# A change to a kernel

A Trainium2 kernel in raw Bass. Each change is traced through the code before it is run; then its result is given, and at the end why.

## The inputs

From the reference program:

~~~python
kernel_name = 'mk_seq_preln_d2_jaxref_r8_2c1e12'
~~~

The reference program's inputs, by name, type and shape:

~~~text
L0_attn_x: float32 [8, 1024, 128]
L0_attn_q_w: float32 [128, 128]
L0_attn_k_w: float32 [128, 128]
L0_attn_v_w: float32 [128, 128]
L0_attn_o_w: float32 [128, 128]
L0_attn_cs_w1: float32 [32, 128]
L0_attn_cs_b1: float32 [32]
L0_attn_cs_w2: float32 [16, 32]
L0_attn_cs_b2: float32 [16]
L0_attn_decay_params: float32 [16, 8]
L0_ffn_Wg: float32 [8, 128]
L0_ffn_W1: float32 [8, 352, 128]
L0_ffn_W2: float32 [8, 128, 352]
L0_ffn_W3: float32 [8, 352, 128]
L1_attn_Win: float32 [128, 128]
L1_attn_b_in: float32 [128]
L1_attn_Wg: float32 [128, 128]
L1_attn_bg: float32 [128]
L1_attn_Wout: float32 [128, 128]
L1_attn_bout: float32 [128]
L1_attn_convw: float32 [128, 3]
L1_attn_convb: float32 [128]
L1_attn_A: float32 [128, 16]
L1_attn_Wb: float32 [128, 16]
L1_attn_bb: float32 [16]
L1_attn_Wc: float32 [128, 16]
L1_attn_bc: float32 [16]
L1_attn_Wdt: float32 [128, 128]
L1_attn_bdt: float32 [128]
L1_ffn_gate_w: float32 [8, 128]
L1_ffn_gate_bias: float32 [8]
L1_ffn_w1: float32 [8, 128, 128]
L1_ffn_w3: float32 [8, 128, 128]
L1_ffn_w2: float32 [8, 128, 128]
L1_ffn_sw1: float32 [256, 128]
L1_ffn_sw3: float32 [256, 128]
L1_ffn_sw2: float32 [128, 256]
~~~

## The kernel

This version passes the check below. Parts that the changes do not touch are left out, as marked.

~~~python
from contextlib import ExitStack
import concourse.bass as bass
from concourse import mybir
F32 = mybir.dt.float32
BF16 = mybir.dt.bfloat16
F16 = mybir.dt.float16
U32 = mybir.dt.uint32
ALU = mybir.AluOpType
ACT = mybir.ActivationFunctionType
AX = mybir.AxisListType
P = 128
EPS = 1e-5
FIRST = 16
LAM_MAX = 0.9995
class Signal:
    def __init__(self, sem, per_batch, first=0):
        self.sem = sem
        self.per_batch = per_batch
        self.first = first
    def at(self, batch, n):
        return batch * self.per_batch + (n + self.first)
class BankUses:
    def __init__(self, uses, filled, read):
        self.uses = uses
        self.place = {u[0]: i for i, u in enumerate(uses)}
        assert len(self.place) == len(uses)
        self.filled = Signal(filled, len(uses))
        self.read = {r: Signal(s, sum(u[2] == r for u in uses), first=FIRST) for r, s in read.items()}
    def bank(self, name):
        return self.uses[self.place[name]][1]
    def wait_filled(self, eng, b, name):
        eng.wait_ge(self.filled.sem, self.filled.at(b, self.place[name] + 1))
    def wait_bank_free(self, eng, b, name):
        i = self.place[name]
        before = [u[0] for u in self.uses[:i] if u[1] == self.uses[i][1]]
        if before:
            self.wait_read(eng, b, before[-1])
    def wait_read(self, eng, b, name):
        i = self.place[name]
# ... lines 40 to 42 left out
    def wait_read_before(self, eng, b, name):
        i = self.place[name]
# ... lines 45 to 47 left out
        eng.wait_ge(self.read[reader].sem, self.read[reader].at(b, n))
    def wait_last_read(self, eng, b, bank):
        self.wait_read_before(eng, b, [u[0] for u in self.uses if u[1] == bank][-1])
    def wait_all_read(self, eng, b):
# ... lines 52 to 59 stand in the diff
        self.ssm_in, self.ssm_rates, self.ssm_parts = ssm_in, ssm_rates, ssm_parts
        self.ssm_step, self.ssm_gate, self.ssm_out = ssm_step, ssm_gate, ssm_out
        self.tile, self.mixture_out = tile, mixture_out
def mlp_tiles(experts, rows, shared):
# ... lines 64 to 74 left out
def build(nc, t, out):
    B, T, D = t["x"].shape
    TT = T // P
    HW = 512
    NH = T // HW
    TH = HW // P
    E = t["Wg0"].shape[1]
    HEADS = 16
    EF = D // HEADS
    DH = t["cs1"].shape[1]
    NS = t["A"].shape[1]
    BC = 3 * 2 * NS
    R0 = t["W2_0"].shape[1]
    R1 = t["W2_1"].shape[1]
    SH = t["W1_1"].shape[1] // R1 - E
    TILES = {"B": mlp_tiles(E, R0, 0), "D": mlp_tiles(E, R1, SH)}
    NT = {s: len(TILES[s]) for s in "BD"}
    VK = NH * EF
# ... lines 93 to 99 stand in the diff
            return ctx.enter_context(nc.sbuf_tensor(name, shape, dt))
        def sem(name):
            return ctx.enter_context(nc.semaphore(name))
        def signal(name, per_batch):
            return Signal(sem(name), per_batch)
        banks = [ctx.enter_context(nc.psum_tensor(f"bank{i}", [P, HW], F32)) for i in range(8)]
        Wk, Wq = sb("Wk", [P, D]), sb("Wq", [P, D])
        Wo = sb("Wo", [P, EF, D])
        cs1 = sb("cs1_w", [P, DH])
        cs2 = sb("cs2_w", [DH, P])
        Win, Wz, Wdt, Wout = (sb(n, [P, D]) for n in ("Win_w", "Wz_w", "Wdt_w", "Wout_w"))
        Wbc = sb("Wbc_w", [P, BC])
        SPLIT = {n: t[n].shape[1] for n in ("Wv", "W1_0", "W3_0", "W1_1", "W3_1")}
        Whi = {n: sb(f"{n}_hi", [P, m], F16) for n, m in SPLIT.items()}
        Wlo = {n: sb(f"{n}_lo", [P, m], F16) for n, m in SPLIT.items()}
        W1 = {"B": "W1_0", "D": "W1_1"}
        W3 = {"B": "W3_0", "D": "W3_1"}
        W2 = {s: sb(f"W2_{s}w", [P, NT[s], D]) for s in "BD"}
        Wgate = {"B": sb("Wg_0w", [P, E]), "D": sb("Wg_1w", [P, E])}
        gate_bias = sb("gate_bias", [P, E])
        cols = sb("cols", [P, 10])
        COL = {n: i for i, n in enumerate(("decay", "cs_b2", "cs_b1", "b_in", "bg", "bout", "convb", "bdt", "bbc"))}
# ... lines 122 to 130 stand in the diff
        ident16 = sb("ident16", [P, P], BF16)
        sel_bc = sb("sel_bc", [BC, 2 * NS, P], BF16)
        sel_gate = sb("sel_gate", [3 * E, E, P], BF16)
        expert_no = sb("expert_no", [P, TT, E])
        expert_i = sb("expert_i", [P, TT * E], U32)
        neg_half = sb("neg_half", [P, TT])
        eps_t = sb("eps_t", [P, TT])
# ... lines 138 to 144 stand in the diff
                ("out", "C", B - 1): x1, ("in", "D", B - 1): x1, ("norm", "D", B - 1): x0}
        stats_b = sb("stats_b", [P, TT, 6])
        mv_b, ve_b, rstd_b = sb("mv_b", [P, TT, 2]), sb("ve_b", [P, TT]), sb("rstd_b", [P, TT])
        upad = sb("upad", [P, T + 2])
        xs = sb("xs", [P, T])
        dt = sb("dt", [P, T])
        w = sb("w", [P, T])
        z = sb("z", [P, T])
        y = sb("y", [P, T])
        arena = sb("arena", [P, 10 * T])
        dA = arena[:, 0:4 * T].rearrange("p (r n) -> p r n", n=T)
        dBx = arena[:, 4 * T:6 * T].rearrange("p (r n) -> p r n", n=T)
        hst = arena[:, 6 * T:8 * T].rearrange("p (r n) -> p r n", n=T)
# ... lines 158 to 164 stand in the diff
        sp_abs, sp_log = prod[:, 0, :], prod[:, 1, :]
        bc_f, bc_r = arena[0:BC, 4 * T:5 * T], arena[0:BC, 5 * T:6 * T]
        hid, lam_th, lam, kT, qT = xs[0:DH, :], dt, w, z, y
        kv = arena[:, 4 * T:5 * T].rearrange("p (r n) -> p r n", n=HW)
        xA = arena[:, 5 * T:6 * T].bitcast(F16)
        qs = arena[:, 8 * T:10 * T].rearrange("p (r n) -> p r n", n=HW)
        S = arena[:, 0:EF * HW].rearrange("p (r n) -> p r n", n=HW)
        x_parts = {s: sb(f"x_parts{s}", [P, 2 * T], F16) for s in "BD"}
        x_parts["A"] = xA
        def parts_of(s, b):
            buf = x_parts[{("B", 0): "D", ("D", B - 1): "B"}.get((s, b), s) if isinstance(b, int) else s]
            return buf[:, 0:T], buf[:, T:2 * T]
# ... lines 177 to 180 left out
        XN = {"A": upad[:, 1:T + 1].rearrange("p (j d) -> p j d", d=D), "B": x0,
              "C": xs[:].rearrange("p (j d) -> p j d", d=D), "D": x4}
        def stream(role, s, b):
            usual = {"in": XIN, "out": XOUT, "norm": XN}[role][s]
# ... lines 185 to 199 stand in the diff
        g_idx = sb("g_idx", [P, TT, 8], U32)
        g_idf = sb("g_idf", [P, TT, 2])
        g_mx, g_sum, g_rs, g_den, g_rd = (sb(f"g_{n}", [P, TT]) for n in ("mx", "sum", "rs", "den", "rd"))
        g_parts = sb("g_parts", [P, TT, 3, E], BF16)
        gT = {s: sb(f"gT{s}", [3 * E, T], BF16) for s in "BD"}
        norm_uses = [("lnT0", 5, "act"), ("lnT1", 6, "act")]
        usesA = list(norm_uses)
# ... lines 207 to 215 left out
        usesC = list(norm_uses)
# ... lines 217 to 219 left out
        for s in range(NS + 2):
            for kind, n in (("B", s), ("C", s - 2)):
                if 0 <= n < NS:
# ... lines 223 to 227 left out
        def gate_first(s, k):
            if not 0 <= k < NH * NT[s]:
                return None
            h, i = divmod(k, NT[s])
# ... lines 232 to 234 left out
            return h * E + e
# ... lines 236 to 248 left out
        U = {}
        for s, uses in (("A", usesA), ("B", mixture_uses("B")), ("C", usesC), ("D", mixture_uses("D")),
                        ("PB", usesP), ("PD", usesP)):
            U[s] = BankUses(uses, sem(f"{s}_bank_filled"),
# ... lines 253 to 264 stand in the diff
        veps = {s: signal(f"{s}_var_eps_done", 1) for s in "ABCD"}
        rstd = {s: signal(f"{s}_rstd_done", 1) for s in "ABCD"}
        xn = {s: signal(f"{s}_normalised", TT) for s in "ABCD"}
        xT = {s: signal(f"{s}_norm_f32_moved", NH) for s in "ABD"}
# ... lines 269 to 277 left out
        c_dA, c_scan = signal("C_dA", NS), signal("C_scan", NS)
        c_sum, c_yz = signal("C_sum", NS - 1), signal("C_y_gated", 1)
        GATE_STEPS = {"B": 18, "D": 15}
        g_step = {s: signal(f"{s}_gate_steps", GATE_STEPS[s]) for s in "BD"}
        g_exp, g_done = ({s: signal(f"{s}_gate_{n}", 1) for s in "BD"} for n in ("exp", "parts"))
# ... lines 283 to 285 left out
        def wait_silu_slot(eng, s, b, k, done):
            if k >= RS[s]:
                U[s].wait_read(eng, b, f"b{k - RS[s]}")
                return
            o = OTHER[s]
            last = [j for j in range(NH * NT[o] - RS[o], NH * NT[o]) if j % RS[o] == k % RS[s]]
# ... lines 292 to 297 left out
        def wait_weights(eng, s):
            eng.wait_ge(s_w[s], 16 * N_W[s])
        def half(ap, h):
            return ap[:, h * HW:(h + 1) * HW]
# ... lines 302 to 316 left out
                e.tile(s, b, k, done)
            for h in range(NH):
                e.mixture_out(s, b, h, done)
        def norm_now(e, s, b):
# ... lines 321 to 331 stand in the diff
            n = NH * NT[s]
            first, last = A_FIRST, n - A_TAIL
            units = steady((first, last, VK + LAG), n)
            for k in range(n):
                mixture_step(e, s, b, k, done, before)
                if k == 0:
                    e.norm_transposed("A", a, done)
                if k == 1:
                    e.attention_start(a)
                for u in units.get(k, ()):
                    e.attention_step(a, u, done)
                if ahead and k == DOWN_LAG + NH:
                    e.stats(*ahead)
                if ahead and k == DOWN_LAG + NH + 2:
                    e.norm(*ahead)
                if k == last:
                    for h in range(NH):
                        e.attention_end(a, h)
                if k == last + 1:
                    e.stats(*prep)
                if k == last + 3:
                    e.norm(*prep)
                if k == last + 4:
                    e.norm_transposed(*prep, done)
# ... lines 356 to 358 left out
        def ssm_beside(e, c, s, b, done, prep, before, ahead):
            n = NH * NT[s]
            first, last = C_FIRST, n - C_TAIL[s]
            units = steady((first, last, 3 * (NS + 2)), n)
            for k in range(n):
                mixture_step(e, s, b, k, done, before)
                if k == 0:
                    e.norm_transposed("C", c, done)
                if k == 1:
                    e.ssm_in(c)
                if k == first - 4:
                    e.ssm_rates(c)
# ... lines 371 to 378 left out
                if k == last + 3:
                    e.stats(*prep)
                if k == last + 5:
                    e.norm(*prep)
                if k == last + 6:
                    e.norm_transposed(*prep, done)
                if k == last + 7:
                    e.logits(*prep)
                if ahead and k == last - 4:
                    e.stats(*ahead)
                if ahead and k == last - 2:
                    e.norm(*ahead)
            e.gates(*prep)
        def prepare(e, s, b, done):
            norm_now(e, s, b)
            e.norm_transposed(s, b, done)
            e.logits(s, b)
            e.gates(s, b)
        def counts(**n):
# ... lines 398 to 408 stand in the diff
                ssm_beside(e, i, "B", i + 1, counts(A=i + 2, B=i + 1, C=i, D=i, PB=i + 2, PD=i), ("D", i),
                           ("D", i - 1), ("A", i + 2))
                attention_beside(e, i + 2, "D", i, counts(A=i + 2, B=i + 2, C=i + 1, D=i, PB=i + 2, PD=i + 1),
                                 ("B", i + 2), ("B", i + 1), ("C", i + 1))
# ... lines 413 to 415 left out
            norm_now(e, "C", i + 1)
# ... lines 417 to 421 left out
        def nothing(*_):
# ... lines 423 to 425 left out
        def _(sp):
            xv = t["x"].rearrange("b (j p) d -> b p j d", p=P)
            ov = out.rearrange("b (j p) d -> b p j d", p=P)
            def load_x(b):
# ... lines 430 to 442 stand in the diff
            for j in range(per):
                rows = min(P, R0 - j * P)
                sp.dma_start(w2v[0:rows, :, j, :],
                             t["W2_0"][:, j * P:j * P + rows, :].rearrange("e r d -> r e d")).then_inc(s_w["B"], 16)
            for dst, n in ((Win, "Win"), (Wz, "Wz"), (Wdt, "Wdt"), (Wout, "Wout"), (Wbc, "Wbc"), (convw, "convw"), (A_sb, "A")):
                sp.dma_start(dst[:], t[n]).then_inc(s_w["C"], 16)
            for n in ("b_in", "bg", "bout", "convb", "bdt"):
                sp.dma_start(col[n], t[n]).then_inc(s_w["C"], 16)
            sp.dma_start(col["bbc"][0:BC], t["bbc"]).then_inc(s_w["C"], 16)
            sp.dma_start(Wgate["D"][:], t["Wg1"]).then_inc(s_w["D"], 16)
            sp.dma_start(gate_bias[:], t["gate_bias"]).then_inc(s_w["D"], 16)
            sp.dma_start(W2["D"][:], t["W2_1"].rearrange("e r d -> r e d")).then_inc(s_w["D"], 16)
            def next_x(b):
                sp.wait_ge(xl["B"].sem, xl["B"].at(b, 1))
                U["PB"].wait_filled(sp, b, "logits")
                load_x(b + 1)
            def store_x(b):
                U["D"].wait_read(sp, b, LAST_OUT)
                sp.dma_start(ov[b], x4[:, :, :]).then_inc(x_out.sem, 16)
            next_x(0)
            next_x(1)
            with sp.Fori(0, B - 3) as b:
                store_x(b)
                next_x(b + 2)
            for b in range(B - 3, B):
                store_x(b)
            sp.wait_ge(x_out.sem, x_out.at(B, 0))
        @block.gpsimd
# ... lines 471 to 498 stand in the diff
                pool.wait_ge(veps[s].sem, veps[s].at(b, 1))
                pool.tensor_tensor(rstd_b[:], ve_b[:], neg_half[:], ALU.pow).then_inc(rstd[s].sem, 1)
            def attention_step(b, u, done):
                k = u - 1
# ... lines 503 to 507 left out
                pool.tensor_tensor(qs[:, k % 4, :], half(qT, k // EF), S[:, k % EF, :], ALU.mult).then_inc(a_qs.sem, 1)
            def ssm_gate(b):
                add_state(b, NS - 1)
            def add_state(b, n):
# ... lines 512 to 514 left out
                pool.tensor_tensor(y[:], y[:], prod[:, n % 2, :], ALU.add).then_inc(c_sum.sem, 1)
            def ssm_step(b, u, done):
                s, part = divmod(u, 3)
                if part == 0 and 1 <= s - 3:
                    add_state(b, s - 3)
            def tile(s, b, step, done):
# ... lines 521 to 525 left out
                    return
                q = k // NT[s] * E + e
                U[s].wait_read(pool, b, f"g{q}")
                U[s].wait_read(pool, b, f"a{k}")
# ... lines 530 to 544 stand in the diff
            def filled(s, ins):
                ins.then_inc(U[s].filled.sem, 1)
            def product(bank, weight, c0, c1, s, b, h):
                hi, lo = Whi[weight][:, c0:c1], Wlo[weight][:, c0:c1]
# ... lines 549 to 552 left out
            def norm_transposed(s, b, done):
                u = NORM_U[s]
                wait_banks(pe, ("A", "C", "PB", "PD"), done_now(s, b, done))
                for h in range(NH):
                    bank = fill(u, b, f"lnT{h}")
                    for j in range(TH):
                        pe.wait_ge(xn[s].sem, xn[s].at(b, h * TH + j + 1))
                        last = pe.transpose(bank[:, j * P:(j + 1) * P], stream("norm", s, b)[:, h * TH + j, :], ident[:])
# ... lines 561 to 568 left out
            def transpose_out(s, b, h, acc):
                U[s].wait_read(pe, b, f"{acc}{h}")
                bank = fill(s, b, f"outT{h}")
                for j in range(TH):
                    last = pe.transpose(bank[:, j * P:(j + 1) * P], oT[s][:, h, j * P:(j + 1) * P], ident[:])
# ... lines 574 to 577 left out
            def value(b, k):
                f = k % EF
                filled("A", product(fill("A", b, f"v{k}"), "Wv", f * P, (f + 1) * P, "A", b, k // EF))
            def attention_start(b):
# ... lines 582 to 589 left out
                pe.wait_ge(xl["A"].sem, xl["A"].at(b, 1))
                for k in range(LAG):
                    value(b, k)
            def attention_step(b, u, done):
# ... lines 594 to 606 left out
            def attention_end(b, h):
                transpose_out("A", b, h, "o")
            def ssm_in(b):
# ... lines 610 to 613 left out
            def ssm_rates(b):
# ... lines 615 to 619 left out
            def ssm_step(b, u, done):
                s, part = divmod(u, 3)
# ... lines 622 to 658 left out
            def down_product(s, b, k, done):
# ... lines 660 to 664 left out
                if i == 0:
                    fill(s, b, f"y{h}")
                last = pe.matmul(banks[4][:], W2[s][0:rows, i, :], h_ring[0:rows, k % RH, :],
# ... lines 668 to 670 left out
            def tile(s, b, k, done):
# ... lines 672 to 682 left out
                if k < n:
                    h, i = divmod(k, NT[s])
                    _, _, rows, r0 = TILES[s][i]
                    filled(s, product(fill(s, b, f"a{k}", rows=rows), W1[s], r0, r0 + rows, s, b, h))
# ... lines 687 to 690 left out
                if 0 <= j < n:
                    h, i = divmod(j, NT[s])
                    _, _, rows, r0 = TILES[s][i]
                    filled(s, product(fill(s, b, f"b{j}", rows=rows), W3[s], r0, r0 + rows, s, b, h))
                if k >= DOWN_LAG:
                    down_product(s, b, k - DOWN_LAG, done)
            def mixture_out(s, b, h, done):
                if h == 0:
                    for u in ("A", "C", "PB", "PD"):
# ... lines 700 to 705 stand in the diff
                mixture_out=mixture_out, logits=logits, gates=nothing), pe)
        @block.scalar
# ... lines 708 to 721 stand in the diff
                return banks[U[s].bank(name)][0:rows, :]
            def norm_transposed(s, b, done):
                u = NORM_U[s]
                for h in range(NH):
# ... lines 726 to 731 left out
            def attention_start(b):
                for h in range(NH):
                    U["A"].wait_filled(act, b, f"cs{h}")
                    read("A", act.activation(half(hid, h), bank("A", f"cs{h}", DH), ACT.Tanh, bias=col["cs_b1"][0:DH]))
                for h in range(NH):
                    U["A"].wait_filled(act, b, f"k{h}")
                    read("A", act.activation(half(kT, h), bank("A", f"k{h}"), ACT.Copy, scale=down["Wv"]))
# ... lines 739 to 741 left out
                for h in range(NH):
                    U["A"].wait_filled(act, b, f"lam{h}")
                    ins = act.activation(half(lam_th, h), bank("A", f"lam{h}"), ACT.Tanh, bias=half_b2[:], scale=0.5)
                    read("A", ins)
            def attention_step(b, u, done):
# ... lines 747 to 751 left out
            def attention_end(b, h):
                if h == 0:
                    attention_step(b, VK + LAG, None)
            def ssm_in(b):
                for h in range(NH):
                    U["C"].wait_filled(act, b, f"u{h}")
                    read("C", act.activation(upad[:, 1 + h * HW:1 + (h + 1) * HW], bank("C", f"u{h}"), ACT.Identity,
# ... lines 759 to 762 left out
            def ssm_rates(b):
                act.wait_ge(c_conv.sem, c_conv.at(b, 3))
                act.activation(xs[:], conv[:], ACT.Silu).then_inc(c_xs.sem, 1)
                for h in range(NH):
                    U["C"].wait_filled(act, b, f"dt{h}")
                    act.activation(half(sp_abs, h), bank("C", f"dt{h}"), ACT.Abs, bias=col["bdt"]).then_inc(c_sp.sem, 1)
# ... lines 769 to 774 left out
                act.activation(sp_abs, sp_abs, ACT.Exp, scale=-1.0).then_inc(c_sp.sem, 1)
                act.wait_ge(c_sp.sem, c_sp.at(b, NH + 1))
                act.activation(sp_log, sp_abs, ACT.Ln, bias=1.0).then_inc(c_sp.sem, 1)
            def ssm_parts(b):
                act.wait_ge(c_r.sem, c_r.at(b, 1))
                for dst, rows, s in ((bc_parts, slice(2 * NS, 4 * NS), c_midc), (bc_mid, slice(4 * NS, 6 * NS), c_mid)):
                    act.copy(dst[rows, :], bc_r[rows, :]).then_inc(s.sem, 1)
            def decay(b, n):
                if n >= 4:
                    act.wait_ge(c_scan.sem, c_scan.at(b, n - 3))
                act.activation(dA[:, n % 4, :], dt[:], ACT.Exp, scale=A_sb[:, n:n + 1]).then_inc(c_dA.sem, 1)
            def ssm_step(b, u, done):
                s, part = divmod(u, 3)
                if u == 0:
                    act.wait_ge(c_dt.sem, c_dt.at(b, 1))
                    decay(b, 0)
                    decay(b, 1)
                elif part == 0 and s % 2 == 1 and s + 1 < NS:
                    decay(b, s + 1)
                    decay(b, s + 2)
            def ssm_out(b):
                for h in range(NH):
                    U["C"].wait_filled(act, b, f"o{h}")
                    read("C", act.activation(oT["C"][:, h, :], bank("C", f"o{h}"), ACT.Identity, bias=col["bout"]))
# ... lines 799 to 802 left out
            def gate_rows(s, b, q, done):
                if q >= RG:
                    k = max(k for k in range(NH * NT[s]) if gate_first(s, k) == q - RG + 1) - 1
# ... lines 806 to 810 left out
                read(s, act.copy(g_ring[:, q % RG, :], bank(s, f"g{q}")))
            def tile(s, b, k, done):
                if k == GATE_LAG:
                    U[s].wait_filled(act, b, "gT")
                    read(s, act.copy(gT[s][:], banks[U[s].bank("gT")].bitcast(BF16)[0:3 * E, :]))
# ... lines 816 to 818 left out
                if k < NH * NT[s]:
# ... lines 820 to 822 left out
                    read(s, act.activation(s_ring[0:rows, k % RS[s], :], bank(s, f"a{k}", rows), ACT.Silu,
                                           scale=down[W1[s]][0:rows]))
                h, i = divmod(k - DOWN_LAG, NT[s])
                if h >= 0 and i == NT[s] - 1:
# ... lines 827 to 832 stand in the diff
                mixture_out=nothing, logits=nothing, gates=gates), act)
        @block.vector
# ... lines 835 to 869 stand in the diff
                return banks[U[s].bank(name)][0:rows, :]
            BEFORE = {"B": "A", "C": "B", "D": "C"}
            def row_stats(s, b):
                x = stream("in", s, b)
# ... lines 874 to 877 left out
                for j in range(TT):
                    dve.bn_stats(stats_b[:, j, :], x[:, j, :]).then_inc(stats[s].sem, 1)
                for j in range(TT):
                    dve.wait_ge(stats[s].sem, stats[s].at(b, j + 1))
                    dve.sem_inc(s_turn_dve, 1)
                    dve.bn_aggr(mv_b[:, j, :], stats_b[:, j, :]).then_inc(mv[s].sem, 1)
            def norm(s, b):
                x = stream("in", s, b)
                if stream("norm", s, b) is x4:
                    dve.wait_ge(x_out.sem, x_out.at(b, 0))
                dve.wait_ge(mv[s].sem, mv[s].at(b, TT))
                dve.wait_ge(rstd[s].sem, rstd[s].at(b, 1))
                for j in range(TT):
                    dve.tensor_scalar(stream("norm", s, b)[:, j, :], x[:, j, :], mv_b[:, j, 0:1], rstd_b[:, j:j + 1],
                                      ALU.subtract, ALU.mult).then_inc(xn[s].sem, 1)
            def norm_transposed(s, b, done):
                if s != "C":
                    U[NORM_U[s]].wait_read(dve, b, f"lnT{NH - 1}")
                    dve.tensor_tensor(x_lo(s, b), normT(s, b), x_hi(s, b), ALU.subtract).then_inc(xl[s].sem, 1)
            def add_residual(s, b, h):
                U[s].wait_filled(dve, b, f"outT{h}")
                js = slice(h * TH, (h + 1) * TH)
                read(s, dve.tensor_tensor(stream("out", s, b)[:, js, :].rearrange("p j d -> p (j d)"),
                                          bank(s, f"outT{h}"),
                                          stream("in", s, b)[:, js, :].rearrange("p j d -> p (j d)"), ALU.add))
# ... lines 903 to 906 left out
                read("A", dve.tensor_tensor(kv[:, k % 2, :], bank("A", f"v{k}"), half(kT, k // EF), ALU.mult))
            def attention_start(b):
                for h in range(NH):
                    U["A"].wait_read(dve, b, f"lam{h}")
                    dve.tensor_scalar(half(lam, h), half(lam_th, h), lam_mul[:], lam_add[:],
                                      ALU.mult, ALU.add).then_inc(a_lin.sem, 1)
# ... lines 913 to 917 left out
            def attention_step(b, k, done):
# ... lines 919 to 927 left out
                dve.tensor_tensor_scan(S[:, f, :], half(lam, h), kv[:, k % 2, :],
                                       0.0 if h == 0 else S[:, f, HW - 1:HW], ALU.mult,
                                       ALU.add).then_inc(a_scan.sem, 1)
            def attention_end(b, h):
                add_residual("A", b, h)
            def ssm_in(b):
                U["C"].wait_read(dve, b, f"u{NH - 1}")
                dve.tensor_scalar(conv[:], upad[:, 1:T + 1], convw[:, 1:2], col["convb"], ALU.mult,
                                  ALU.add).then_inc(c_conv.sem, 1)
                for i in (0, 2):
                    dve.wait_ge(c_conv.sem, c_conv.at(b, 1 + i // 2))
                    dve.scalar_tensor_tensor(out=conv[:], in0=upad[:, i:T + i], scalar=convw[:, i:i + 1], in1=conv[:],
                                             op0=ALU.mult, op1=ALU.add).then_inc(c_conv.sem, 1)
            def ssm_rates(b):
                for h in range(NH):
                    dve.wait_ge(c_sp.sem, c_sp.at(b, h + 1))
                    read("C", dve.tensor_scalar(half(dt, h), bank("C", f"dt{h}"), col["bdt"], 0.0, ALU.add, ALU.max))
            def ssm_parts(b):
                dve.wait_ge(c_hi.sem, c_hi.at(b, 1))
                dve.tensor_tensor(bc_r, bc_f, bc_parts[:], ALU.subtract).then_inc(c_r.sem, 1)
                dve.wait_ge(c_sp.sem, c_sp.at(b, NH + 2))
                U["C"].wait_read(dve, b, f"dt{NH - 1}")
                dve.tensor_tensor(dt[:], dt[:], sp_log, ALU.add).then_inc(c_dt.sem, 1)
                dve.wait_ge(c_mid.sem, c_mid.at(b, 1))
                dve.tensor_tensor(bc_parts[4 * NS:6 * NS, :], bc_r[4 * NS:6 * NS, :], bc_mid[4 * NS:6 * NS, :],
                                  ALU.subtract).then_inc(c_lo.sem, 1)
                dve.wait_ge(c_dt.sem, c_dt.at(b, 1))
                dve.tensor_tensor(w[:], dt[:], xs[:], ALU.mult).then_inc(c_w.sem, 1)
            def ssm_step(b, u, done):
                s, part = divmod(u, 3)
# ... lines 958 to 965 left out
                        read("C", dve.tensor_tensor(half(dBx[:, s % 2, :], h), bank("C", f"B{s}_{h}"), half(w, h),
                                                    ALU.mult))
                if part == 1 and 0 <= s - 1 < NS:
# ... lines 969 to 973 left out
                    dve.tensor_tensor_scan(hst[:, n % 2, :], dA[:, n % 4, :], dBx[:, n % 2, :], 0.0, ALU.mult,
                                           ALU.add).then_inc(c_scan.sem, 1)
                if part == 2 and 0 <= s - 2:
# ... lines 977 to 980 left out
                    dst = y if n == 0 else prod[:, n % 2, :]
                    for h in range(NH):
                        U["C"].wait_filled(dve, b, f"C{n}_{h}")
                        read("C", dve.tensor_tensor(half(dst, h), bank("C", f"C{n}_{h}"), half(hst[:, n % 2, :], h),
                                                    ALU.mult))
            def ssm_gate(b):
                dve.wait_ge(c_sum.sem, c_sum.at(b, NS - 1))
                U["C"].wait_read(dve, b, f"z{NH - 1}")
                dve.tensor_tensor(w[:], y[:], z[:], ALU.mult).then_inc(c_yz.sem, 1)
# ... lines 990 to 992 left out
            def gates(s, b):
# ... lines 994 to 1013 left out
                dve.sem_inc(s_turn_dve, 1)
                for j in range(TT):
                    ins = dve.max(g_top[:, j, :], pick[:, j, :])
                step(ins)
                dve.sem_inc(s_turn_dve, 1)
                for j in range(TT):
# ... lines 1020 to 1022 left out
                step(dve.tensor_tensor(g_m[:], expert_no[:], bc(g_idf[:, :, 0]), ALU.is_equal))
                step(dve.tensor_tensor(g_r1[:], expert_no[:], bc(g_idf[:, :, 1]), ALU.is_equal))
                step(dve.tensor_tensor(g_m[:], g_m[:], g_r1[:], ALU.add))
                step(dve.tensor_tensor(g_ms[:], g_m[:], g_sc[:], ALU.mult))
                if s == "B":
                    step(dve.tensor_reduce(g_den[:], g_ms[:], AX.X, ALU.add))
                    step(dve.tensor_scalar(g_den[:], g_den[:], 1e-20, None, ALU.add))
                    step(dve.reciprocal(g_rd[:], g_den[:]))
                    step(dve.tensor_tensor(g_ms[:], g_ms[:], bc(g_rd[:]), ALU.mult))
                step(dve.tensor_copy(g_parts[:, :, 0, :], g_ms[:]))
                step(dve.tensor_tensor(g_r1[:], g_ms[:], g_parts[:, :, 0, :], ALU.subtract))
                step(dve.tensor_copy(g_parts[:, :, 1, :], g_r1[:]))
                dve.tensor_tensor(g_parts[:, :, 2, :], g_r1[:], g_parts[:, :, 1, :], ALU.subtract).then_inc(g_done[s].sem, 1)
                assert count[0] == GATE_STEPS[s], count
            def tile(s, b, step, done):
# ... lines 1038 to 1046 left out
                read(s, dve.scalar_tensor_tensor(out=h_ring[0:rows, k % RH, :], in0=bank(s, f"b{k}", rows),
                                                 scalar=down[W3[s]][0:rows], in1=s_ring[0:rows, k % RS[s], :],
                                                 op0=ALU.mult, op1=ALU.mult))
            def mixture_out(s, b, h, done):
                if s == "D":
# ... lines 1052 to 1057 stand in the diff
                mixture_out=mixture_out, logits=nothing, gates=gates), dve)
def kernel(**inputs):
    import numpy as np
    import concourse.bacc as bacc
    from concourse import mybir as mb
    from concourse.bass_utils import run_bass_kernel_spmd
    i = {k: np.asarray(v) for k, v in inputs.items()}
    H, EF = 16, 8
    D = 128
    def column(v):
        return v.reshape(-1, 1)
    def rows(v):
        return v.reshape(-1, v.shape[-1]).T
    bc = np.concatenate([i["L1_attn_Wb"], i["L1_attn_Wc"]], axis=1)
    bbc = np.concatenate([i["L1_attn_bb"], i["L1_attn_bc"]])
    v_t = i["L0_attn_v_w"].T.reshape(D, H, EF)
    o_t = i["L0_attn_o_w"].T.reshape(H, EF, D)
    t = {
        "x": i["L0_attn_x"],
        "Wk": i["L0_attn_k_w"].T, "Wq": i["L0_attn_q_w"].T,
        "Wv": np.repeat(v_t.transpose(0, 2, 1), EF, axis=2).reshape(D, -1),
        "Wo": np.repeat(o_t, EF, axis=0),
        "cs1": i["L0_attn_cs_w1"].T, "cs2": np.repeat(i["L0_attn_cs_w2"].T, EF, axis=1),
        "cs_b1": column(i["L0_attn_cs_b1"]), "cs_b2": column(np.repeat(i["L0_attn_cs_b2"], EF)),
        "decay": column(i["L0_attn_decay_params"]),
        "Wg0": i["L0_ffn_Wg"].T, "W1_0": rows(i["L0_ffn_W1"]), "W3_0": rows(i["L0_ffn_W3"]),
# ... lines 1084 to 1089 left out
        "Wg1": i["L1_ffn_gate_w"].T, "gate_bias": np.repeat(i["L1_ffn_gate_bias"].reshape(1, -1), D, axis=0),
        "W1_1": np.concatenate([rows(i["L1_ffn_w1"]), i["L1_ffn_sw1"].T], axis=1),
        "W3_1": np.concatenate([rows(i["L1_ffn_w3"]), i["L1_ffn_sw3"].T], axis=1),
        "W2_1": np.concatenate([i["L1_ffn_w2"].transpose(0, 2, 1), i["L1_ffn_sw2"].T.reshape(2, D, D)], axis=0),
# ... lines 1094 to 1104 left out
~~~

## The check

Each version is built for the chip and then run in the instruction-level simulator with its race detector on. The run must end, and the outputs must be finite and agree with the reference within bounds. A version can fail by a data race, a semaphore race, a deadlock, NaN or inf, wrong values, a read of memory that it has not written, or a refusal by the build. The simulator fills memory that was never written with NaN and refuses most reads of bytes that still belong to an earlier tile. The race detector takes semaphore waits and drains, with what follows from them, as order. Queue order serves between TensorE's matmuls and transposes, except in the row-tile case below; on another engine it does not order a compute instruction's write after an earlier compute instruction's read, whatever the distance. It also counts as data races, when nothing orders them, two engines on one PSUM bank and 32-partition quadrant, reads included; two matmuls from different row tiles of one tiling mode into one bank and quadrant; and two Pool instructions in which different Q7 cores both read or both write the same 16 partitions, the cores being counted from each operand's start partition. A wait on an engine's compute instruction covers its earlier compute instructions. Most reads of SBUF or PSUM bytes last written under another tensor's name are refused, padding included.

## Change 1, to the kernel above

~~~diff
--- before.py
+++ after.py
@@ -52,8 +52,10 @@
         for s in self.read.values():
             eng.wait_ge(s.sem, s.at(b, 0))
 class Steps:
-    def __init__(self, stats, norm, norm_transposed, attention_start, attention_step, attention_end, ssm_in, ssm_rates,
+    def __init__(self, start, weights_peak, weights_scale, weights_split, loaded, stats, norm, norm_transposed, attention_start, attention_step, attention_end, ssm_in, ssm_rates,
                  ssm_parts, ssm_step, ssm_gate, ssm_out, tile, mixture_out, logits, gates):
+        self.start, self.weights_peak, self.weights_scale = start, weights_peak, weights_scale
+        self.weights_split, self.loaded = weights_split, loaded
         self.stats, self.norm, self.norm_transposed, self.logits, self.gates = stats, norm, norm_transposed, logits, gates
         self.attention_start, self.attention_step = attention_start, attention_step
         self.attention_end = attention_end
@@ -93,7 +95,7 @@
     LAG = 2
     GATE_LAG, SECOND_LAG, DOWN_LAG = 2, 3, 5
     A_FIRST, A_TAIL = 5, 7
-    C_FIRST, C_TAIL = 8, {"B": 9, "D": 8}
+    C_FIRST, C_TAIL = 9, {"B": 9, "D": 8}
     ctx = ExitStack()
     with ctx:
         def sb(name, shape, dt=F32):
@@ -122,9 +124,10 @@
         col = {n: cols[:, i:i + 1] for n, i in COL.items()}
         convw = sb("convw_w", [P, 3])
         A_sb = sb("A_w", [P, NS])
-        wmax, wmin, wabs, wtop = (sb(n, [P, len(SPLIT)]) for n in ("wmax", "wmin", "wabs", "wtop"))
+        wpeak, wfloor, wtop = (sb(n, [P, len(SPLIT)]) for n in ("wpeak", "wfloor", "wtop"))
         wexp, wscale, winv = (sb(n, [P, len(SPLIT)], U32) for n in ("wexp", "wscale", "winv"))
         place = {n: i for i, n in enumerate(SPLIT)}
+        GROUPS = (slice(0, 1), slice(1, len(SPLIT)))
         up = {n: wscale[:, i:i + 1].bitcast(F32) for n, i in place.items()}
         down = {n: winv[:, i:i + 1].bitcast(F32) for n, i in place.items()}
         ident = sb("ident", [P, P])
@@ -138,7 +141,9 @@
         tb = sb("tanh_base", [P, 1])
         lam_mul, lam_add = sb("lam_mul", [P, 1]), sb("lam_add", [P, 1])
         half_b2 = sb("half_b2", [P, 1])
-        x0, x1, x2, x3, x4 = (sb(f"x{i}", [P, TT, D]) for i in range(5))
+        x0, x3, x4 = (sb(f"x{i}", [P, TT, D]) for i in (0, 3, 4))
+        x12 = sb("x12", [P, 2 * TT, D])
+        x1, x2 = x12[:, 0:TT, :], x12[:, TT:2 * TT, :]
         XIN = {"A": x0, "B": x1, "C": x2, "D": x3}
         XOUT = {"A": x1, "B": x2, "C": x3, "D": x4}
         ENDS = {("out", "A", 0): x3, ("in", "B", 0): x3,
@@ -158,7 +163,14 @@
         prod = arena[:, 8 * T:10 * T].rearrange("p (r n) -> p r n", n=T)
         bc_parts = sb("bc_parts", [BC, T], BF16)
         bc_mid = sb("bc_mid", [BC, T], BF16)
-        oT_mix = sb("oT_mix", [P, NH, HW])
+        RS = {"B": 6, "D": 5}
+        RG, RH = 3, 4
+        slots = max(RS.values())
+        mix_arena = sb("mix_arena", [P, slots + RH + RG + NH, HW])
+        s_ring = mix_arena[:, 0:slots, :]
+        h_ring = mix_arena[:, slots:slots + RH, :]
+        g_ring = mix_arena[:, slots + RH:slots + RH + RG, :]
+        oT_mix = mix_arena[:, slots + RH + RG:, :]
         oT = {"A": arena[:, 6 * T:7 * T].rearrange("p (r n) -> p r n", n=HW)}
         oT.update({"C": oT["A"], "B": oT_mix, "D": oT_mix})
         conv = y
@@ -185,15 +197,13 @@
             return ENDS.get((role, s, b), usual) if isinstance(b, int) else usual
         def normT(s, b):
             return stream("norm", s, b)[:, :, :].rearrange("p j d -> p (j d)")
-        at, stage = 0, {}
-        for n, m in SPLIT.items():
-            stage[n] = arena[:, at:at + m]
-            at += m
-        RS = {"B": 6, "D": 5}
-        RG, RH = 3, 4
-        s_ring = sb("s_ring", [P, max(RS.values()), HW])
-        h_ring = sb("h_ring", [P, RH, HW])
-        g_ring = sb("g_ring", [P, RG, HW])
+        flat = mix_arena[:, :, :].rearrange("p r n -> p (r n)")
+        stage = {"Wv": x4[:, :, :].rearrange("p j d -> p (j d)"),
+                 "W3_1": x12[:, :, :].rearrange("p j d -> p (j d)")[:, 0:SPLIT["W3_1"]]}
+        at = 0
+        for n in ("W1_0", "W3_0", "W1_1"):
+            stage[n] = flat[:, at:at + SPLIT[n]]
+            at += SPLIT[n]
         g_lg, g_e, g_sc, g_sel, g_m, g_ms, g_r1 = (sb(f"g_{n}", [P, TT, E]) for n in
                                                    ("lg", "e", "sc", "sel", "m", "ms", "r1"))
         g_top = sb("g_top", [P, TT, 8])
@@ -253,12 +263,13 @@
                             {"act": sem(f"{s}_bank_read_act"), "dve": sem(f"{s}_bank_read_dve")})
         NORM_U = {"A": "A", "B": "PB", "C": "C", "D": "PD"}
         s_w = {n: sem(f"loaded_weights_{n}") for n in "ABCD"}
-        s_st = sem("staged_weights")
-        s_cons, s_cons0 = sem("constants_ready"), sem("zeros_ready")
+        s_st = {n: sem(f"staged_{n}") for n in SPLIT}
+        s_cons, s_cons0, s_ident = sem("constants_ready"), sem("zeros_ready"), sem("ident_ready")
         s_turn_dve, s_turn_pool = sem("dve_wait_passed"), sem("pool_wait_passed")
         s_base, s_lamc = sem("tanh_decay_ready"), sem("decay_scalars_ready")
-        s_wm, s_wt, s_ws, s_hi, s_lo = (sem(n) for n in ("weight_maxima", "weight_max_of_all", "weight_scales",
-                                                         "weight_hi_parts", "weight_lo_parts"))
+        s_wm, s_wf, s_wt, s_ws, s_hi, s_lo = (sem(n) for n in (
+            "weight_maxima", "weight_floors", "weight_max_of_all", "weight_scales", "weight_hi_parts",
+            "weight_lo_parts"))
         x_in, x_out = signal("x_loaded", 16), Signal(sem("x_stored"), 16, first=16)
         stats = {s: signal(f"{s}_stats_done", TT) for s in "ABCD"}
         mv = {s: signal(f"{s}_mean_var_done", TT) for s in "ABCD"}
@@ -321,11 +332,25 @@
             e.stats(s, b)
             e.norm(s, b)
         def attention_alone(e, a, done):
-            norm_now(e, "A", a)
+            e.start()
+            e.weights_peak("Wv")
+            e.stats("A", a)
+            e.weights_scale(0)
+            e.norm("A", a)
+            e.weights_split("Wv")
+            e.loaded("A")
             e.norm_transposed("A", a, done)
             e.attention_start(a)
+            mixtures = list(SPLIT)[1:]
             for u in range(VK + LAG):
                 e.attention_step(a, u, done)
+                if u < len(mixtures):
+                    e.weights_peak(mixtures[u])
+                if u == len(mixtures) + 1:
+                    e.weights_scale(1)
+                i, odd = divmod(u - len(mixtures) - 3, 2)
+                if not odd and 0 <= i < len(mixtures):
+                    e.weights_split(mixtures[i])
             for h in range(NH):
                 e.attention_end(a, h)
         def attention_beside(e, a, s, b, done, prep, before, ahead):
@@ -398,11 +423,14 @@
             return n
         def program(e, eng):
             attention_alone(e, 0, counts(A=0, C=0, PB=0, PD=0, B=0, D=0))
+            e.loaded("B")
             prepare(e, "B", 0, counts(A=1, C=0, PB=0, PD=0))
             norm_now(e, "A", 1)
             attention_beside(e, 1, "B", 0, counts(A=1, B=0, C=0, D=0, PB=1, PD=0), ("B", 1), None, None)
             mixture_rest(e, "B", 0, counts(A=2, B=0, C=0, D=0, PB=2, PD=0))
+            e.loaded("C")
             norm_now(e, "C", 0)
+            e.loaded("D")
             ssm_beside(e, 0, "B", 1, counts(A=2, B=1, C=0, D=0, PB=2, PD=0), ("D", 0), None, ("A", 2))
             attention_beside(e, 2, "D", 0, counts(A=2, B=2, C=1, D=0, PB=2, PD=1), ("B", 2), ("B", 1), ("C", 1))
             with eng.Fori(1, B - 2) as i:
@@ -430,13 +458,17 @@
                 sp.dma_start(x0[:, :, :], xv[b]).then_inc(x_in.sem, 16)
             sp.sem_inc(x_out.sem, x_out.first)
             load_x(0)
-            for n in SPLIT:
-                sp.dma_start(stage[n], t[n]).then_inc(s_st, 16)
-            for dst, n in ((Wk, "Wk"), (Wq, "Wq"), (cs1, "cs1"), (cs2, "cs2"), (Wo, "Wo")):
+            def load_stage(*names):
+                for n in names:
+                    sp.dma_start(stage[n], t[n]).then_inc(s_st[n], 16)
+            load_stage("Wv")
+            for dst, n in ((cs1, "cs1"), (Wk, "Wk"), (Wq, "Wq"), (cs2, "cs2")):
                 sp.dma_start(dst[:], t[n]).then_inc(s_w["A"], 16)
             for n in ("decay", "cs_b2"):
                 sp.dma_start(col[n], t[n]).then_inc(s_w["A"], 16)
             sp.dma_start(col["cs_b1"][0:DH], t["cs_b1"]).then_inc(s_w["A"], 16)
+            sp.dma_start(Wo[:], t["Wo"]).then_inc(s_w["A"], 16)
+            load_stage("W1_0", "W3_0", "W1_1", "W3_1")
             sp.dma_start(Wgate["B"][:], t["Wg0"]).then_inc(s_w["B"], 16)
             per = -(-R0 // P)
             w2v = W2["B"][:, :, :].rearrange("p (e j) d -> p e j d", j=per)
@@ -471,28 +503,36 @@
         def _(pool):
             for s in "BD":
                 pool.sem_inc(m_sg[s].sem, 1)
-            zeroed = (ident, ident16, sel_bc, sel_gate)
-            for m in zeroed:
-                pool.memset(m[:], 0.0).then_inc(s_cons0, 1)
+            pool.memset(ident[:], 0.0).then_inc(s_cons0, 1)
             pool.memset(neg_half[:], -0.5)
             pool.memset(eps_t[:], EPS)
-            pool.memset(upad[:, 0:1], 0.0)
-            pool.memset(upad[:, T + 1:T + 2], 0.0)
-            pool.iota(expert_i[:], pattern=[[0, TT], [1, E]], base=0, channel_multiplier=0).then_inc(s_cons0, 1)
-            pool.wait_ge(s_cons0, len(zeroed) + 1)
-            pool.tensor_copy(expert_no[:, :, :].rearrange("p a b -> p (a b)"), expert_i[:]).then_inc(s_cons, 1)
-            for m in (ident, ident16):
-                pool.affine_select(out=m[:], in_=m[:], compare_op=ALU.not_equal, fill=1.0, base=0,
+            pool.wait_ge(s_cons0, 1)
+            pool.affine_select(out=ident[:], in_=ident[:], compare_op=ALU.not_equal, fill=1.0, base=0,
+                               pattern=[[-1, P]], channel_multiplier=1).then_inc(s_ident, 1)
+            def loaded(s):
+                if s != "A":
+                    return
+                zeroed = (ident16, sel_bc, sel_gate)
+                for m in zeroed:
+                    pool.memset(m[:], 0.0).then_inc(s_cons0, 1)
+                pool.memset(upad[:, 0:1], 0.0)
+                pool.memset(upad[:, T + 1:T + 2], 0.0)
+                pool.iota(expert_i[:], pattern=[[0, TT], [1, E]], base=0, channel_multiplier=0).then_inc(s_cons0, 1)
+                pool.wait_ge(s_cons0, len(zeroed) + 2)
+                pool.tensor_copy(expert_no[:, :, :].rearrange("p a b -> p (a b)"), expert_i[:]).then_inc(s_cons, 1)
+                pool.affine_select(out=ident16[:], in_=ident16[:], compare_op=ALU.not_equal, fill=1.0, base=0,
                                    pattern=[[-1, P]], channel_multiplier=1).then_inc(s_cons, 1)
-            done = 0
-            for m, rows in ((sel_bc, 2 * NS), (sel_gate, E)):
-                for part in range(3):
-                    pool.affine_select(out=m[:], in_=m[:], compare_op=ALU.not_equal, fill=1.0, base=-part * rows,
-                                       pattern=[[-1, rows], [0, P]], channel_multiplier=1).then_inc(s_cons, 1)
-                    done += 1
-                    pool.wait_ge(s_cons, 3 + done)
-            pool.wait_ge(s_wm, 2 * len(SPLIT) + 2)
-            pool.partition_all_reduce(wtop[:], wabs[:], P, bass.bass_isa.ReduceOp.max).then_inc(s_wt, 1)
+                done = 0
+                for m, rows in ((sel_bc, 2 * NS), (sel_gate, E)):
+                    for part in range(3):
+                        pool.affine_select(out=m[:], in_=m[:], compare_op=ALU.not_equal, fill=1.0, base=-part * rows,
+                                           pattern=[[-1, rows], [0, P]], channel_multiplier=1).then_inc(s_cons, 1)
+                        done += 1
+                        pool.wait_ge(s_cons, 2 + done)
+            def weights_scale(g):
+                pool.wait_ge(s_wf, g + 1)
+                pool.partition_all_reduce(wtop[:, GROUPS[g]], wfloor[:, GROUPS[g]], P,
+                                          bass.bass_isa.ReduceOp.max).then_inc(s_wt, 1)
             def inverse_deviation(s, b):
                 pool.wait_ge(mv[s].sem, mv[s].at(b, TT))
                 pool.tensor_tensor(ve_b[:], mv_b[:, :, 1], eps_t[:], ALU.add).then_inc(veps[s].sem, 1)
@@ -530,15 +570,21 @@
                 slot = s_ring[0:rows, k % RS[s], :]
                 pool.tensor_tensor(slot, slot, g_ring[0:rows, q % RG, :], ALU.mult).then_inc(m_sg[s].sem, 1)
             program(Steps(
+                start=nothing, weights_peak=nothing, weights_scale=weights_scale, weights_split=nothing, loaded=loaded,
                 stats=inverse_deviation, norm=nothing, norm_transposed=nothing, attention_start=nothing, attention_step=attention_step,
                 attention_end=nothing, ssm_in=nothing, ssm_rates=nothing, ssm_parts=nothing, ssm_step=ssm_step,
                 ssm_gate=ssm_gate, ssm_out=nothing, tile=tile, mixture_out=nothing, logits=nothing, gates=nothing), pool)
         @block.tensor
         def _(pe):
-            pe.wait_ge(s_cons, 9)
-            for s in "ABCD":
+            def loaded(s):
                 wait_weights(pe, s)
-            pe.wait_ge(s_lo, len(SPLIT))
+                if s == "A":
+                    pe.wait_ge(s_ident, 1)
+                if s == "B":
+                    pe.wait_ge(s_cons, 8)
+                parts = {"A": "Wv", "B": "W3_0", "D": "W3_1"}
+                if s in parts:
+                    pe.wait_ge(s_lo, place[parts[s]] + 1)
             def fill(s, b, name, cols=HW, rows=P):
                 U[s].wait_bank_free(pe, b, name)
                 return banks[U[s].bank(name)][0:rows, 0:cols]
@@ -700,6 +746,7 @@
                         U[u].wait_all_read(pe, done[u])
                 transpose_out(s, b, h, "y")
             program(Steps(
+                start=nothing, weights_peak=nothing, weights_scale=nothing, weights_split=nothing, loaded=loaded,
                 stats=nothing, norm=nothing, norm_transposed=norm_transposed, attention_start=attention_start,
                 attention_step=attention_step, attention_end=attention_end, ssm_in=ssm_in, ssm_rates=ssm_rates,
                 ssm_parts=nothing, ssm_step=ssm_step, ssm_gate=nothing, ssm_out=ssm_out, tile=tile,
@@ -708,14 +755,17 @@
         def _(act):
             for s in U:
                 act.sem_inc(U[s].read["act"].sem, FIRST)
-            for s in "AC":
-                wait_weights(act, s)
-            act.activation(tb[:], col["decay"], ACT.Tanh, scale=0.5).then_inc(s_base, 1)
-            act.mul(half_b2[:], col["cs_b2"], 0.5).then_inc(s_base, 1)
-            act.wait_ge(s_base, 2)
-            act.wait_ge(s_ws, 5)
-            for n in SPLIT:
+            def start():
+                wait_weights(act, "A")
+                act.activation(tb[:], col["decay"], ACT.Tanh, scale=0.5).then_inc(s_base, 1)
+                act.mul(half_b2[:], col["cs_b2"], 0.5).then_inc(s_base, 1)
+                act.wait_ge(s_base, 2)
+            def weights_split(n):
+                act.wait_ge(s_ws, 3 if n == "Wv" else 6)
                 act.activation(Whi[n][:], stage[n], ACT.Copy, scale=up[n]).then_inc(s_hi, 1)
+            def loaded(s):
+                if s == "C":
+                    wait_weights(act, s)
             def read(s, ins):
                 ins.then_inc(U[s].read["act"].sem, 1)
             def bank(s, name, rows=P):
@@ -827,6 +877,7 @@
                     U[s].wait_filled(act, b, f"y{h}")
                     read(s, act.copy(oT[s][:, h, :], bank(s, f"y{h}")))
             program(Steps(
+                start=start, weights_peak=nothing, weights_scale=nothing, weights_split=weights_split, loaded=loaded,
                 stats=nothing, norm=nothing, norm_transposed=norm_transposed, attention_start=attention_start,
                 attention_step=attention_step, attention_end=attention_end, ssm_in=ssm_in, ssm_rates=ssm_rates,
                 ssm_parts=ssm_parts, ssm_step=ssm_step, ssm_gate=nothing, ssm_out=ssm_out, tile=tile,
@@ -835,35 +886,38 @@
         def _(dve):
             for s in U:
                 dve.sem_inc(U[s].read["dve"].sem, FIRST)
-            for s in "ACD":
-                wait_weights(dve, s)
-            dve.wait_ge(s_cons, 9)
-            dve.wait_ge(s_base, 2)
-            dve.tensor_scalar(lam_mul[:], tb[:], 0.05, 0.05, ALU.mult, ALU.add).then_inc(s_lamc, 1)
-            dve.tensor_scalar(lam_add[:], tb[:], 0.55, 0.55, ALU.mult, ALU.add).then_inc(s_lamc, 1)
-            dve.wait_ge(s_st, 16 * len(SPLIT))
-            for i, n in enumerate(SPLIT):
-                dve.tensor_reduce(wmax[:, i:i + 1], stage[n], AX.X, ALU.max).then_inc(s_wm, 1)
-                dve.tensor_reduce(wmin[:, i:i + 1], stage[n], AX.X, ALU.min).then_inc(s_wm, 1)
-            dve.wait_ge(s_wm, 2 * len(SPLIT))
-            dve.scalar_tensor_tensor(out=wabs[:], in0=wmin[:], scalar=-1.0, in1=wmax[:], op0=ALU.mult,
-                                     op1=ALU.max).then_inc(s_wm, 1)
-            dve.wait_ge(s_wm, 2 * len(SPLIT) + 1)
-            dve.tensor_scalar(wabs[:], wabs[:], 1e-30, None, ALU.max).then_inc(s_wm, 1)
-            dve.wait_ge(s_wt, 1)
-            dve.tensor_scalar(wexp[:], wtop[:].bitcast(U32), 0x7F800000, None, ALU.bitwise_and).then_inc(s_ws, 1)
-            dve.wait_ge(s_ws, 1)
-            TOP = 12
-            dve.tensor_scalar(wscale[:], wexp[:], -1.0, float((254 + TOP) << 23), ALU.mult, ALU.add).then_inc(s_ws, 1)
-            dve.tensor_scalar(winv[:], wexp[:], float(TOP << 23), None, ALU.subtract).then_inc(s_ws, 1)
-            dve.wait_ge(s_ws, 3)
-            dve.wait_ge(s_lamc, 2)
-            dve.sem_inc(s_ws, 2)
-            for i, n in enumerate(SPLIT):
-                dve.wait_ge(s_hi, i + 1)
+            def weights_peak(n):
+                i = place[n]
+                dve.wait_ge(s_st[n], 16)
+                dve.tensor_reduce(wpeak[:, i:i + 1], stage[n], AX.X, ALU.max,
+                                  apply_absolute_value=True).then_inc(s_wm, 1)
+            def weights_scale(g):
+                TOP = 12
+                own = GROUPS[g]
+                dve.wait_ge(s_wm, own.stop)
+                dve.tensor_scalar(wfloor[:, own], wpeak[:, own], 1e-30, None, ALU.max).then_inc(s_wf, 1)
+                dve.wait_ge(s_wt, g + 1)
+                dve.tensor_scalar(wexp[:, own], wtop[:, own].bitcast(U32), 0x7F800000, None,
+                                  ALU.bitwise_and).then_inc(s_ws, 1)
+                dve.wait_ge(s_ws, 3 * g + 1)
+                dve.tensor_scalar(wscale[:, own], wexp[:, own], -1.0, float((254 + TOP) << 23), ALU.mult,
+                                  ALU.add).then_inc(s_ws, 1)
+                dve.tensor_scalar(winv[:, own], wexp[:, own], float(TOP << 23), None, ALU.subtract).then_inc(s_ws, 1)
+                dve.wait_ge(s_ws, 3 * g + 3)
+            def weights_split(n):
+                dve.wait_ge(s_hi, place[n] + 1)
                 dve.scalar_tensor_tensor(out=Wlo[n][:], in0=stage[n], scalar=up[n], in1=Whi[n][:], op0=ALU.mult,
                                          op1=ALU.subtract).then_inc(s_lo, 1)
-            dve.wait_ge(s_lo, len(SPLIT))
+            def loaded(s):
+                wait_weights(dve, s)
+                if s == "A":
+                    dve.wait_ge(s_base, 2)
+                    dve.tensor_scalar(lam_mul[:], tb[:], 0.05, 0.05, ALU.mult, ALU.add).then_inc(s_lamc, 1)
+                    dve.tensor_scalar(lam_add[:], tb[:], 0.55, 0.55, ALU.mult, ALU.add).then_inc(s_lamc, 1)
+                    dve.wait_ge(s_lamc, 2)
+                if s == "B":
+                    dve.wait_ge(s_cons, 8)
+                    dve.wait_ge(s_lo, len(SPLIT))
             def read(s, ins):
                 ins.then_inc(U[s].read["dve"].sem, 1)
             def bank(s, name, rows=P):
@@ -1052,6 +1106,8 @@
                     dve.wait_ge(x_out.sem, x_out.at(b, 0))
                 add_residual(s, b, h)
             program(Steps(
+                start=nothing, weights_peak=weights_peak, weights_scale=weights_scale, weights_split=weights_split,
+                loaded=loaded,
                 stats=row_stats, norm=norm, norm_transposed=norm_transposed, attention_start=attention_start,
                 attention_step=attention_step, attention_end=attention_end, ssm_in=ssm_in, ssm_rates=ssm_rates,
                 ssm_parts=ssm_parts, ssm_step=ssm_step, ssm_gate=ssm_gate, ssm_out=ssm_out, tile=tile,
~~~

### Trace

1. Hunks in order.
 - `Steps` gains start, weights_peak, weights_scale, weights_split and loaded.
 - `C_FIRST` goes 8 to 9. wmax/wmin/wabs become wpeak/wfloor, and `GROUPS` is added.
 - x1 and x2 become halves of `x12`. s_ring, h_ring, g_ring and oT_mix become slices of `mix_arena`.
 - Stages move from arena to x4 (Wv), x12 (W3_1) and mix_arena (W1_0, W3_0, W1_1).
 - `s_st` becomes one semaphore per weight; `s_ident` and `s_wf` are new.
 - `attention_alone` interleaves the weight work, and `program` calls `loaded("B"/"C"/"D")`.
 - SP reorders its loads. Pool keeps three memsets and one select up front; the other constants go to `loaded("A")`.
 - PE, ACT and DVE waits move into `loaded` and `start`.

2. Shapes. kv has two HW slots in T and qs four in 2T, so T = 1024, NH = 2. Wv has EF*128 = 1024 columns and x4 has TT*D = 1024: it fits. mix_arena is (6+4+3+2)*512 = 7680 floats. W1_0, W3_0 and W1_1 depend on E and R0; that sum is not formed here. SBUF growth is about nil, because the rings only change names.

3. Weight scale counts. `weights_peak` increments s_wm once each: 1 after Wv, 5 after W3_1. `own.stop` is 1 and 5. s_wf gives 1 and 2, and Pool waits `g + 1`. s_wt gives 1 and 2. s_ws gives 1,2,3 and then 4,5,6; DVE waits 3g+1 and 3g+3, ACT waits 3 or 6. The wtop slices are disjoint per group. All match.

4. Interleave. mixtures has 4 names. u = 0..3 peak, u = 5 scale, u = 7, 9, 11, 13 split, out of 18 units. Can this cycle? At u = 5 DVE waits for Pool's reduce, which Pool issues after its own attention_step(5), fed by earlier scans. At u = 7 DVE waits s_hi, which ACT posts after its step 7, fed by PE and earlier reads. SP issues the stage loads with no wait in front. No cycle shows in the printed lines.

5. Could stage bytes be overwritten while still read? The first ring writes by ACT follow PE fills of batch 0 of B. Those use inputs DVE normalises after `loaded("B")`, where `dve.wait_ge(s_lo, len(SPLIT))` stands. DVE reached each s_lo after s_hi, so ACT's stage reads are covered too. Gate rows in g_ring follow DVE's gates, later still. x1 and x2 are written by DVE's residual adds after the same wait; ("out","A",0) is x3. x4 is first rewritten for D. These close.

6. Constants. s_cons0: ident 1, three zeroed, iota: 5 = `len(zeroed) + 2`. s_cons: copy 1, ident16 1, six selects: 8. The inner waits `2 + done` are right, and PE and DVE wait 8 at "B". PE waits s_ident before its first transpose. The upad edges are memset before s_cons posts, and DVE waits 8 before any conv.

7. Removed waits on weights. PE waits A with s_lo 1, B with s_lo 3, C, then D with s_lo 5, each ahead of the matching products. ACT waits A in start and C before the SSM biases. DVE waits all four. `lam_mul` and `lam_add` are written after s_base 2 and waited with s_lamc 2. half_b2 is covered by s_base 2.

8. neg_half and eps_t. Pool now issues:
 - `memset(ident).then_inc(s_cons0, 1)`
 - `memset(neg_half[:], -0.5)`
 - `memset(eps_t[:], EPS)`
 - `wait_ge(s_cons0, 1)`
 - affine_select posting s_ident.

 The wait at 1 is met by ident's memset, which precedes the other two, so it covers neither of them. The old kernel waited `len(zeroed) + 1` = 5, reached only by iota behind both memsets, so they were covered. That wait has now moved into `loaded("A")`.

9. When is eps_t first read? The order in `attention_alone` is start, weights_peak, `e.stats("A", a)`, weights_scale(0), norm, weights_split, `e.loaded("A")`. Pool's stats is inverse_deviation: `wait_ge(mv[s].sem, ...)` and then `tensor_tensor(ve_b[:], mv_b[:, :, 1], eps_t[:], ALU.add)`. So eps_t is read before `loaded("A")`.

10. Does the mv wait bring order from Pool? mv is posted by DVE's bn_aggr. Before it DVE does weights_peak("Wv"), waiting s_st from SP's DMA, then the bn_stats. DVE's old `wait_ge(s_cons, 9)`, which would have carried Pool's memsets over, is removed; the new s_cons wait comes at "B". row_stats has left-out lines 874-877, which could hold another wait. The only post covering the eps_t memset by then is s_ident, and in the printed lines only PE waits for it. PE's first work for lnT comes after DVE's norm, so it cannot feed mv. Nothing printed orders the memset before the read.

11. Is queue order enough? The Trainium skill's GPSIMD Engine Reference says consecutive Pool instructions are no barrier between cores, though here each core reads its own 16 partitions, so real silicon would likely deliver the value. The check, however, takes waits and drains as order and names queue order as serving on TensorE. The kernel's own habit is a semaphore even for distant same-engine reads, as with s_base 2 for half_b2. An unwaited read after write on Pool, one affine_select apart, fits a data race.

12. neg_half. The pow lies behind another Pool step. Between the ve_b add and the pow, one line is hidden in the diff context but `wait_ge(veps[s].sem, ...)` is printed. That wait on a later Pool instruction covers the neg_half memset. Only eps_t is exposed.

13. Remaining places. tensor_reduce with apply_absolute_value works on fp32 in SBUF, and the bitwise and on U32 is unchanged. `stream(...) is x4` still compares the same object. C_FIRST 9 puts ssm_rates at k = 5; lines 371-378 are left out, but a shift by one tile changes no count.

14. Weighing. Counts, aliases and progress all close. The one open place is the eps_t memset against Pool's first `ve_b` add, present on every schedule and met very early. The remaining doubt is whether the detector flags a Pool read after a Pool write at that distance, and what lines 874-877 hold. The forecast is a data race on eps_t.

Verdict before the run: it fails with a data race (chance of passing: 40 in 100).

### Result

The version failed with a data race.

~~~text
RaceCondition: Single-core race (core 0)
READ(eps_t) without proper synchronization with prior op WRITE(eps_t) which is Pool instruction #7, but this READ is only synchronized with Pool instructions through #5.
Prior Instruction I-138 :  PL Memset out=[dt.float32@eps_t_set:[[8, 128], [1, 8]]] mode=Const constant=925353388 
Current Instruction I-144 :  PL TensorTensor wait:S[A_mean_var_done]>=8 out=[dt.float32@ve_b_set:[[8, 128], [1, 8]]] in=[dt.float32@mv_b_set+1:[[16, 128], [2, 8]], dt.float32@eps_t_set:[[8, 128], [1, 8]]] op=AluOpType.add  update:S[A_var_eps_done]++1
~~~

## Trying a fix

Steps 8 to 10 found this fault: the ident memset satisfies `pool.wait_ge(s_cons0, 1)`, while the later eps_t memset (Pool #7, I-138) stays beyond the synchronized #5 when the add I-144 reads it. The counted memset must come last; neg_half is then covered directly too.

~~~diff
--- before.py
+++ after.py
@@ -504,7 +504,7 @@
             for s in "BD":
                 pool.sem_inc(m_sg[s].sem, 1)
-            pool.memset(ident[:], 0.0).then_inc(s_cons0, 1)
             pool.memset(neg_half[:], -0.5)
             pool.memset(eps_t[:], EPS)
+            pool.memset(ident[:], 0.0).then_inc(s_cons0, 1)
             pool.wait_ge(s_cons0, 1)
             pool.affine_select(out=ident[:], in_=ident[:], compare_op=ALU.not_equal, fill=1.0, base=0,
~~~

A wait on a compute instruction covers its engine's earlier compute instructions, so the existing wait at 1 now covers both constants before any statistic is read. No count, tile or wait value changes: s_cons0 still reaches 5 in `loaded("A")`. The remaining risk is a second fault behind this early one, in the new stages that alias x4, x12 and mix_arena or in left-out lines. The printed waits close those, so a pass is expected. Chance of passing: 80 in 100.

The patched version passed the check.

The pass confirms that the existing wait at 1 orders the `eps_t` memset before the `ve_b` add once the counted memset stands last. The patch cures the fault: the wait now stands for completion of all three memsets, and no count changes. It gives up only ident's place ahead of the two small memsets. No printed line shows another place to mend. The patched version was not run on a chip.

## Why change 1 failed

The deciding rule, that Pool queue order does not count as order for this read, comes from the check and the message. A wait on a compute instruction covers that instruction and the compute instructions before it on its engine, not those queued after it. In the passing kernel, `pool.wait_ge(s_cons0, len(zeroed) + 1)` protected both constants, because the iota behind their memsets had to post.

On a chip, harm from the unpatched order is unlikely: both operands have the same 128-partition layout, so each Q7 core reads what it wrote itself. The Trainium skill's GPSIMD Engine Reference describes the stale read only for partitions another core wrote, and has a core finish its share before starting the next instruction.

The trace in hindsight. Steps 8 to 10 decided it. Step 12 is false in "one line is hidden": the hunk ends with the `ve_b` add, and `pool.wait_ge(veps[s].sem, veps[s].at(b, 1))` is the next printed line. Its conclusion on `neg_half` stands. Step 2 is wrong in a detail that decides nothing: by `SH = t["W1_1"].shape[1] // R1 - E` the width of W1_1 goes by E, SH and R1, not R0. Recounted and right: s_cons0 5, s_cons 8, s_ws 3 and 6, 18 units, splits at u = 7, 9, 11, 13. The message's 8 elements confirm T = 1024. The result settles the doubt of step 11, that the checker flags this read one `affine_select` later, and of step 10, that lines 874 to 877 supply no covering wait. Step 4 rested partly on left-out attention steps. Step 5, and with it "The printed waits close those" in the try, rested partly on left-out waits in the tile steps, such as lines 820 to 822. The pass of the patched version shows no deadlock in the one and no race in the other.

To carry over. When a wait moves later, list every unposted write that the old wait covered by position, and check each one's first read against the waits that now precede it, on the same Pool queue too.
